# A change to a kernel

A Trainium2 kernel in raw Bass. Each change is traced through the code before it is run; then its result is given, and at the end why.

## The inputs

The reference program's inputs, by name, type and shape:

~~~text
L0_attn_a_x: float32 [8, 256, 256]
L0_attn_a_q_a_w: float32 [192, 256]
L0_attn_a_q_b_w: float32 [2048, 192]
L0_attn_a_kv_a_w: float32 [128, 256]
L0_attn_a_kv_b_w: float32 [3072, 64]
L0_attn_a_o_w: float32 [256, 2048]
L0_attn_b_wq: float32 [256, 16, 128]
L0_attn_b_wk: float32 [256, 16, 128]
L0_attn_b_wv: float32 [256, 16, 128]
L0_attn_b_wo: float32 [16, 128, 256]
L0_ffn_Wg: float32 [8, 256, 256]
L0_ffn_Wu: float32 [8, 256, 256]
L0_ffn_Wd: float32 [8, 256, 256]
L0_ffn_Wr: float32 [256, 8]
L0_ffn_temperature: float32 [1]
~~~

## The kernel

This version passes the check below. Parts that the changes do not touch are left out, as marked.

~~~python
from contextlib import ExitStack
import concourse.bass as bass
from concourse import mybir
import numpy as np
ALU = mybir.AluOpType
ACT = mybir.ActivationFunctionType
AX = mybir.AxisListType.X
F32 = mybir.dt.float32
F32R = mybir.dt.float32r
P = 128
B, T, D = 8, 256, 256
N = B * T
NT = N // P
KD = D // P
G = 512
NG = N // G
TG = G // P
BG = G // T
H = 16
HP = H // 2
# ... lines 21 to 34 left out
def norm_signals(nc, ctx, c, name):
    sem = lambda n: ctx.enter_context(nc.semaphore(f"{name}_{n}"))
    v = Core()
    v.moments, v.meanvar, v.shifted, v.rstd, v.normed = c.moments, c.meanvar, c.shifted, c.rstd, c.normed
    v.stats_done, v.var_done, v.rstd_done = sem("stats_done"), sem("var_done"), sem("rstd_done")
    v.normed_done, v.turned, v.hi_done, v.lo_done = sem("normed_done"), sem("turned"), sem("hi_done"), sem("lo_done")
    return v
def norm_stats(nc, c, v, dve, s):
    for i in range(TG):
        nc.vector.bn_stats(v.moments[:, i, :], c.x[:, s * TG + i, :]).then_inc(v.stats_done, 1)
    dve.wait_ge(v.stats_done, (2 * s + 1) * TG)
    for i in range(TG):
        nc.vector.bn_aggr(v.meanvar[:, s % 2, i, :], v.moments[:, i, :]).then_inc(v.stats_done, 1)
    dve.wait_ge(v.stats_done, (2 * s + 2) * TG)
    nc.vector.tensor_scalar(v.shifted[:, s % 2], v.meanvar[:, s % 2, :, 1], EPS, None, ALU.add).then_inc(v.var_done, 1)
# ... lines 50 to 56 left out
        ins = nc.vector.tensor_scalar(v.normed[:, i, :], c.x[:, s * TG + i, :], v.meanvar[:, s % 2, i, 0:1], v.rstd[:, s % 2, i:i + 1], ALU.subtract, ALU.mult)
# ... lines 58 to 74 left out
def matmul3(nc, out, left, right, start, stop):
    (lh, ll), (rh, rl) = left, right
    nc.tensor.matmul(out, ll, rh, start=start, stop=False)
    nc.tensor.matmul(out, lh, rl, start=False, stop=False)
    return nc.tensor.matmul(out, lh, rh, start=False, stop=stop)
def opening(nc, c, name, a, x, const, small, temperature, order, weights, stage, stage_in):
    with ExitStack() as ctx:
        sem = lambda n: ctx.enter_context(nc.semaphore(f"{name}_{n}"))
        sb = lambda n, s, d=F32: ctx.enter_context(nc.sbuf_tensor(f"{name}_{n}", s, d))
        small_in = sb("small_in", [P, KD, S_COLS])
        swapped = sb("swapped", [P, 2, G])
        x_in = [sem(f"x_in_{s}") for s in range(NG)]
        const_in, small_read, others_in, small_hi, small_lo = sem("const_in"), sem("small_read"), sem("others_in"), sem("small_hi"), sem("small_lo")
        half_set, wr_zero = sem("half_set"), sem("wr_zero")
        q1_ready, q2_ready, keys_ready = sem("q1_ready"), sem("q2_ready"), sem("keys_ready")
        q1_hi, q1_lo, q2_hi, q2_lo = sem("q1_hi"), sem("q1_lo"), sem("q2_hi"), sem("q2_lo")
        rope_read, swap_done, sin_done, rotated = sem("rope_read"), sem("swap_done"), sem("sin_done"), sem("rotated")
        keys_hi, keys_lo, turned, values_done = sem("keys_hi"), sem("keys_lo"), sem("turned"), sem("values_done")
        fold_ready, fold_hi = sem("fold_ready"), sem("fold_hi")
# ... lines 94 to 96 left out
        TURNED = lambda s: c.ps[:, 6 + s % 2, 0:TG * KVR]
        slot = lambda s: slice(s * G, (s + 1) * G)
        block = ctx.enter_context(nc.Block())
        @block.sync
        def _(sp):
            tiles = lambda s: slice(s * TG, (s + 1) * TG)
# ... lines 103 to 113 left out
        def _(pe):
# ... lines 115 to 118 left out
            def project(s, parts):
# ... lines 120 to 122 left out
                for m, out, read, count, ready in ((0, Q1, q1_lo, s, q1_ready), (1, Q2, q2_lo, s, q2_ready), (2, KEYS(s), swap_done, s - 1, keys_ready))[parts]:
                    after(pe, read, count)
                    col = slice(m * P, (m + 1) * P)
# ... lines 126 to 128 left out
            def turn_keys(s):
                pe.wait_ge(rope_read, s + 1)
                after(pe, values_done, s - 1)
                for i in range(TG):
                    t = s * TG + i
# ... lines 134 to 136 left out
            project(0, slice(0, 2))
            turn_rows(1)
            project(0, slice(2, 3))
            for s in range(1, NG):
                if s + 1 < NG:
                    turn_rows(s + 1)
                project(s, slice(0, 3))
# ... lines 144 to 146 left out
            for h, bank in ((0, Q1), (1, Q2)):
                fold_product(nc, bank, stage, h).then_inc(fold_ready, 1)
            turn_keys(NG - 1)
        @block.scalar
        def _(act):
# ... lines 152 to 156 left out
            def queries(s):
# ... lines 158 to 162 left out
                after(act, rotated, s - 1)
                swap_a(nc, KEYS(s), swapped[:, s % 2, :]).then_inc(swap_done, 1)
            def keys_values(s):
# ... lines 166 to 168 left out
                nc.scalar.copy(a.values[:, s * TG:(s + 1) * TG, :], TURNED(s).rearrange("p (t d) -> p t d", d=KVR)).then_inc(values_done, 1)
# ... lines 170 to 177 left out
            for h, bank in ((0, Q1), (1, Q2)):
                act.wait_ge(fold_ready, h + 1)
                fold_upper(nc, bank, stage, a.wh, h).then_inc(fold_hi, 1)
            keys_values(NG - 1)
        @block.vector
        def _(dve):
# ... lines 184 to 214 left out
            nc.vector.reciprocal(c.inv_temperature[:], c.temperature[:])
            for h, bank in ((0, Q1), (1, Q2)):
                dve.wait_ge(fold_hi, h + 1)
                fold_lower(nc, bank, stage, a.wh, a.wl, h)
# ... lines 219 to 221 left out
        def _(pool):
            def rotate(s):
                pool.wait_ge(swap_done, s + 1)
                after(pool, keys_lo, s - 1)
# ... lines 226 to 229 left out
                nc.gpsimd.tensor_tensor(a.keys[64:128, slot(s)], a.keys[64:128, slot(s)], swapped[64:128, s % 2, :], ALU.add).then_inc(rotated, 1)
# ... lines 231 to 244 left out
def fold_product(nc, bank, stage, h):
    r = slice(64 * h, 64 * h + 64)
    for m in range(2):
        ins = nc.tensor.matmul(bank[:, m * KVR:(m + 1) * KVR], stage[r, A_PASS + m * P:A_PASS + (m + 1) * P], stage[r, A_K:A_K + KVR], start=True, stop=True)
    return ins
def fold_parts(bank, stage, w, h):
    rot = stage[:, A_ROT:A_ROT + 4 * ROT].rearrange("p (m h d) -> p m h d", m=2, h=2)
    return ((w[:, :, h, 0:KVR], bank[:, 0:2 * KVR].rearrange("p (m d) -> p m d", m=2)), (w[:, :, h, KVR:P], rot[:, :, h]))
def fold_upper(nc, bank, stage, wh, h):
    for upper, source in fold_parts(bank, stage, wh, h):
        ins = nc.scalar.copy(upper, source)
    return ins
def fold_lower(nc, bank, stage, wh, wl, h):
    for (upper, source), (lower, _) in zip(fold_parts(bank, stage, wh, h), fold_parts(bank, stage, wl, h)):
        ins = nc.vector.tensor_tensor(lower, source, upper.bitcast(F32), ALU.subtract)
# ... lines 260 to 263 left out
ALL_ROWS, ROT_ROWS = slice(0, P), slice(64, P)
# ... lines 265 to 274 left out
def times_table(engine, c, out, src, rows, col):
    return engine.tensor_tensor(by_batch(out), by_batch(src), table(c, rows, col), ALU.mult)
def after(engine, semaphore, count):
    if not isinstance(count, int) or count > 0:
        engine.wait_ge(semaphore, count)
PAIRS = 4
def moved(it, s, j, by):
    at = PAIRS * s + j + by
    return it + at // (PAIRS * NG), at // PAIRS % NG, at % PAIRS
def attention_a(nc, c, name, a, weights, stage, stage_in, norm, ahead):
    with ExitStack() as ctx:
        sem = lambda n: ctx.enter_context(nc.semaphore(f"{name}_{n}"))
        sb = lambda n, s, d=F32: ctx.enter_context(nc.sbuf_tensor(f"{name}_{n}", s, d))
        wh, wl = a.wh, a.wl
        woh, wol = sb("woh", [P, D], F32R), sb("wol", [P, D], F32R)
# ... lines 290 to 292 left out
        negmax, total, inv = (sb(n, [P, PAIRS, 2]) for n in ("negmax", "total", "inv"))
        probs = sb("probs", [P, PAIRS, 2, T])
        probsT = sb("probsT", [P, 2, 2, T])
        mh, ml = sb("mh", [P, 2, G], F32R), sb("ml", [P, 2, G], F32R)
        fold_ready, fold_hi, fold_lo = sem("fold_ready"), sem("fold_hi"), sem("fold_lo")
        wo_ready, wo_hi, wo_lo = sem("wo_ready"), sem("wo_hi"), sem("wo_lo")
        proj_ready, rope_read, rotated, q_hi, q_lo = sem("proj_ready"), sem("rope_read"), sem("rotated"), sem("q_hi"), sem("q_lo")
        scores_ready, maxed, exp_done, inv_done, scaled = sem("scores_ready"), sem("maxed"), sem("exp_done"), sem("inv_done"), sem("scaled")
        turned, probsT_done, pv_done, mix_hi, mix_lo = sem("turned"), sem("probsT_done"), sem("pv_done"), sem("mix_hi"), sem("mix_lo")
        out_ready, out_added, swap_done, sin_done = sem("out_ready"), sem("out_added"), sem("swap_done"), sem("sin_done")
        S = lambda j: c.ps[:, j % 2, :]
# ... lines 304 to 306 left out
        OUT = c.ps[:, 7, :]
        folded_out = OUT[:, 0:D]
        LAST = (HP - 1, NG - 1, PAIRS - 1)
        slot_no = lambda it, s: it * NG + s
        pair_no = lambda it, s, j: (it * NG + s) * PAIRS + j
# ... lines 312 to 320 left out
        def _(pe):
            def fold_query(it, h):
                if h == 0:
                    pe.wait_ge(stage_in, 16 * (it + 1))
                after(pe, rope_read, 2 * NG * it + h - 1)
                after(pe, swap_done, 2 * NG * it + h - 1)
                fold_product(nc, PROJ(h), stage, h).then_inc(fold_ready, 1)
            def fold_output(it):
                after(pe, out_added, 2 * NG * it)
                for h in range(2):
                    ins = nc.tensor.matmul(folded_out[64 * h:64 * h + 64], stage[:, A_V + h * KVR:A_V + (h + 1) * KVR], stage[:, A_O + h * D:A_O + (h + 1) * D], start=True, stop=True)
                ins.then_inc(wo_ready, 1)
            def project(it, s, h):
                if s == 0:
                    after(pe, fold_lo, 2 * it + h - 1)
                after(pe, rope_read, 2 * slot_no(it, s) + h - 1)
                after(pe, swap_done, 2 * slot_no(it, s) + h - 1)
                g = slice(s * G, (s + 1) * G)
# ... lines 339 to 344 left out
            def scores(it, s, j):
                g = pair_no(it, s, j)
                h, b = j // 2, j % 2
                if b == 0:
                    pe.wait_ge(q_lo, 2 * slot_no(it, s) + h + 1)
                after(pe, exp_done, g - 1)
                keys = slice(s * G + b * T, s * G + (b + 1) * T)
                for q in range(2):
                    rows = slice(b * T + q * P, b * T + (q + 1) * P)
                    ins = matmul3(nc, S(j)[:, q * T:(q + 1) * T], (qh[:, s % 2, h, rows], ql[:, s % 2, h, rows]), (a.kh[:, keys], a.kl[:, keys]), True, True)
                ins.then_inc(scores_ready, 1)
            def turn(it, s, j):
                g = pair_no(it, s, j)
                pe.wait_ge(scaled, g + 1)
                after(pe, probsT_done, g)
                for q in range(2):
                    for k in range(2):
                        ins = nc.tensor.transpose(TURN[:, k * T + q * P:k * T + (q + 1) * P], probs[:, j, q, k * P:(k + 1) * P], c.ident)
                ins.then_inc(turned, 1)
            def mix(it, s, j):
                g = pair_no(it, s, j)
                h, b = j // 2, j % 2
                pe.wait_ge(probsT_done, g + 1)
                if j == 0:
                    after(pe, mix_lo, slot_no(it, s) - 1)
                for k in range(2):
                    ins = nc.tensor.matmul(MIX(s)[64 * h:64 * h + 64, b * T:(b + 1) * T], a.values[:, s * TG + b * 2 + k, :], probsT[:, j % 2, k, :], start=(k == 0), stop=(k == 1))
                ins.then_inc(pv_done, 1)
            def output(it, s, i, bank=OUT):
                n = slot_no(it, s)
                if i == 0:
                    pe.wait_ge(mix_lo, n + 1)
                    if s == 0:
                        pe.wait_ge(wo_lo, it + 1)
                if bank is OUT:
                    after(pe, out_added, 2 * n + i)
                else:
                    pe.wait_ge(exp_done, PAIRS * NG * HP)
                for t in range(2):
                    tok = slice((2 * i + t) * P, (2 * i + t + 1) * P)
                    ins = matmul3(nc, bank[:, t * D:(t + 1) * D], (mh[:, s % 2, tok], ml[:, s % 2, tok]), (woh[:], wol[:]), True, True)
                ins.then_inc(out_ready, 1)
            def step(it, s, j):
                first, last = it == 0 if isinstance(it, int) else False, it == HP - 1 if isinstance(it, int) else False
# ... lines 389 to 391 left out
                if not (first and s == 0 and j == 0):
                    mix(*moved(it, s, j, -1))
                if j == 0 and not (first and s <= 1):
                    output(*moved(it, s, 0, -2 * PAIRS)[:2], 1)
                if j == 2 and not (first and s == 0):
                    output(*moved(it, s, 0, -PAIRS)[:2], 0)
# ... lines 398 to 423 left out
            output(HP - 1, NG - 2, 1)
            norm_turn(nc, c, norm, pe, 1, norm_banks)
            output(HP - 1, NG - 1, 0, S(0))
            output(HP - 1, NG - 1, 1, S(1))
            norm_turn(nc, c, norm, pe, 2, norm_banks)
        @block.scalar
        def _(act):
# ... lines 431 to 433 left out
            def fold_output(it):
                act.wait_ge(wo_ready, it + 1)
                nc.scalar.copy(woh[:], folded_out).then_inc(wo_hi, 1)
            def swap(it, s, h):
                m = 2 * slot_no(it, s) + h
                act.wait_ge(rope_read, m + 1)
                after(act, rotated, m - 1)
                swap_a(nc, PROJ(h), swapped[:, h, :]).then_inc(swap_done, 1)
            def query_hi(it, s, h):
                n = slot_no(it, s)
                act.wait_ge(rotated, 2 * n + h + 1)
                after(act, scores_ready, PAIRS * (n - 2) + 2 * h + 2)
                nc.scalar.copy(qh[:, s % 2, h, :], raw[:, h, :]).then_inc(q_hi, 1)
            def exps(it, s, j):
                g = pair_no(it, s, j)
                act.wait_ge(maxed, g + 1)
                after(act, turned, g - PAIRS + 1)
                for q in range(2):
                    ins = nc.scalar.activation(probs[:, j, q, :], S(j)[:, q * T:(q + 1) * T], ACT.Exp, bias=negmax[:, j, q:q + 1], accum_out=total[:, j, q:q + 1])
                ins.then_inc(exp_done, 1)
            def take_turned(it, s, j):
                g = pair_no(it, s, j)
                act.wait_ge(turned, g + 1)
                after(act, pv_done, g - 1)
                nc.scalar.copy(probsT[:, j % 2].rearrange("p k t -> p (k t)"), TURN).then_inc(probsT_done, 1)
            def mixed_hi(it, s):
                n = slot_no(it, s)
                act.wait_ge(pv_done, PAIRS * (n + 1))
                after(act, out_ready, 2 * (n - 1))
                nc.scalar.copy(mh[:, s % 2, :], MIX(s)).then_inc(mix_hi, 1)
            def step(it, s, j):
                first, last = it == 0 if isinstance(it, int) else False, it == HP - 1 if isinstance(it, int) else False
# ... lines 466 to 468 left out
                if j == 1 and not (first and s == 0):
# ... lines 470 to 503 left out
        def _(dve):
# ... lines 505 to 507 left out
            def fold_output(it):
                dve.wait_ge(wo_hi, it + 1)
                nc.vector.tensor_tensor(wol[:], folded_out, woh[:].bitcast(F32), ALU.subtract).then_inc(wo_lo, 1)
            def rope(it, s, h):
                m = 2 * slot_no(it, s) + h
                dve.wait_ge(proj_ready, m + 1)
                after(dve, q_lo, m - 1)
                times_table(nc.vector, c, raw[:, h, :], PROJ(h), ALL_ROWS, C_COSA).then_inc(rope_read, 1)
            def row_max(it, s, j):
                dve.wait_ge(scores_ready, pair_no(it, s, j) + 1)
                nc.vector.tensor_reduce(negmax[:, j, :], S(j).rearrange("p (q t) -> p q t", q=2), AX, ALU.max, negate=True).then_inc(maxed, 1)
            def scale(it, s, j):
                g = pair_no(it, s, j)
                dve.wait_ge(exp_done, g + 1)
                nc.vector.reciprocal(inv[:, j, :], total[:, j, :]).then_inc(inv_done, 1)
                dve.wait_ge(inv_done, g + 1)
                for q in range(2):
                    ins = nc.vector.tensor_scalar(probs[:, j, q, :], probs[:, j, q, :], inv[:, j, q:q + 1], None, ALU.mult)
                ins.then_inc(scaled, 1)
            def mixed_lo(it, s):
                n = slot_no(it, s)
                dve.wait_ge(mix_hi, n + 1)
                nc.vector.tensor_tensor(ml[:, s % 2, :], MIX(s), mh[:, s % 2, :].bitcast(F32), ALU.subtract).then_inc(mix_lo, 1)
            def add_out(it, s, i, bank=OUT):
                dve.wait_ge(out_ready, 2 * slot_no(it, s) + i + 1)
                t = s * TG + 2 * i
                nc.vector.tensor_tensor(c.x[:, t:t + 2, :], bank.rearrange("p (t d) -> p t d", d=D), c.x[:, t:t + 2, :], ALU.add).then_inc(out_added, 1)
            def step(it, s, j):
                first, last = it == 0 if isinstance(it, int) else False, it == HP - 1 if isinstance(it, int) else False
                if j == 1 and not (first and s <= 1):
                    add_out(*moved(it, s, 0, -2 * PAIRS)[:2], 1)
                if not (last and s == NG - 1 and j >= 2):
                    row_max(*moved(it, s, j, 2))
                if not (last and s == NG - 1 and j == 3):
                    scale(*moved(it, s, j, 1))
# ... lines 543 to 548 left out
                if j == 3 and not (first and s == 0):
                    add_out(*moved(it, s, 0, -PAIRS)[:2], 0)
                if j == 1 and not (first and s == 0):
# ... lines 552 to 560 left out
            def normalise_stats(s):
                dve.wait_ge(out_added, 2 * slot_no(HP - 1, s) + 2)
# ... lines 563 to 571 left out
            scale(0, 0, 0)
# ... lines 573 to 577 left out
            add_out(HP - 1, NG - 2, 1)
# ... lines 579 to 582 left out
            add_out(HP - 1, NG - 1, 0, S(0))
            add_out(HP - 1, NG - 1, 1, S(1))
# ... lines 585 to 587 left out
        def _(pool):
            def finish_queries(n, s, h):
# ... lines 590 to 594 left out
                nc.gpsimd.tensor_tensor(rows, rows, other, ALU.add).then_inc(rotated, 1)
# ... lines 596 to 604 left out
def attention_b(nc, c, name, w_qkv, w_out, stage, wo_stage, stage_in, wo_in, own_norm, norm, ahead):
    W = T + P
    with ExitStack() as ctx:
        sem = lambda n: ctx.enter_context(nc.semaphore(f"{name}_{n}"))
        sb = lambda n, s, d=F32: ctx.enter_context(nc.sbuf_tensor(f"{name}_{n}", s, d))
        wh, wl = sb("wh", [P, 3, KD, 2 * P], F32R), sb("wl", [P, 3, KD, 2 * P], F32R)
        woh, wol = sb("woh", [P, 2, D], F32R), sb("wol", [P, 2, D], F32R)
# ... lines 612 to 625 stand in the diff
        PROJ = lambda i: c.ps[:, 3 + i % 2, :]
        MIX = lambda h: c.ps[:, 5 + h, :]
        OUT = c.ps[:, 7, :]
        span = [slice(0, P), slice(P, W)]
        flat = lambda w: w.rearrange("p a k d -> p (a k d)")
        parts = [slice(0, 2), slice(2, 3)]
        LAST = (HP - 1, NG - 1, PAIRS - 1)
        slot_no = lambda it, s: it * NG + s
        pair_no = lambda it, s, j: (it * NG + s) * PAIRS + j
        norm_banks = [PROJ(0), PROJ(1)]
        own_banks = [MIX(1), OUT]
# ... lines 637 to 646 left out
        def _(pe):
            def project(it, s, i):
                n = slot_no(it, s)
# ... lines 650 to 654 left out
                else:
                    after(pe, values_done, 2 * n + i - 1)
                col = slice((i // 2) * P, (i // 2) * P + P)
                g = slice(s * G, (s + 1) * G)
# ... lines 659 to 661 left out
            def project_values(it, s, i):
                n = slot_no(it, s)
# ... lines 664 to 667 left out
                for t in range(2):
                    tok = slice(s * G + (2 * i + t) * P, s * G + (2 * i + t + 1) * P)
                    for k in range(KD):
                        ins = matmul3(nc, PROJ(i)[:, t * 2 * P:(t + 1) * 2 * P], (c.xh[:, k, tok], c.xl[:, k, tok]), (wh[:, 2, k, :], wl[:, 2, k, :]), k == 0, k == KD - 1)
                ins.then_inc(vproj_ready, 1)
            def scores(it, s, j):
                g = pair_no(it, s, j)
                h, b = j // 2, j % 2
                if b == 0:
                    pe.wait_ge(rotated, 4 * slot_no(it, s) + 2 * h + 2)
                after(pe, maxed, g - 1)
                for q in range(2):
                    ins = nc.tensor.matmul(S(j)[:, span[q]], qk[:, s % 2, 2 * h, b * T + q * P:b * T + (q + 1) * P], qk[:, s % 2, 2 * h + 1, b * T:b * T + (q + 1) * P], start=True, stop=True)
# ... lines 681 to 687 stand in the diff
                ins.then_inc(turned, 1)
            def mix(it, s, j):
                n, g = slot_no(it, s), pair_no(it, s, j)
                h, b = j // 2, j % 2
                pe.wait_ge(probsT_done, g + 1)
                if j == 0:
                    pe.wait_ge(values_done, 2 * n + 2)
                if b == 0:
                    after(pe, mix_lo, 2 * n + h - 1)
                out = MIX(h)[:, b * T:(b + 1) * T]
# ... lines 698 to 717 stand in the diff
                if not (last and s == NG - 1 and j >= 2):
                    scores(*moved(it, s, j, 2))
                turn(it, s, j)
                if not (first and s == 0 and j == 0):
                    mix(*moved(it, s, j, -1))
                nxt = moved(it, s, 0, PAIRS)[:2]
                if j == 0 and not (last and s == NG - 1):
                    project(*nxt, 2)
# ... lines 726 to 736 stand in the diff
            def head_pair(it):
                for s in range(NG):
                    for j in range(PAIRS):
                        step(it, s, j)
            project(0, 0, 0)
            project(0, 0, 1)
# ... lines 743 to 749 left out
            project(0, 1, 1)
            scores(0, 0, 0)
            scores(0, 0, 1)
            pe.wait_ge(own_norm.lo_done, KD * NG)
            head_pair(0)
            with pe.Fori(1, HP - 1) as it:
# ... lines 756 to 765 stand in the diff
            def split_hi(it, part):
                act.wait_ge(stage_in, 16 * (it + 1))
                if part == 0:
                    after(act, proj_ready, 4 * NG * it)
                else:
                    after(act, vproj_ready, 2 * NG * it)
# ... lines 772 to 778 stand in the diff
                act.wait_ge(rope_read, m + 1)
                after(act, rotated, m - 1)
                swap_b(nc, PROJ(i), swapped[:, i % 2, :]).then_inc(swap_done, 1)
            def exps(it, s, j):
                g = pair_no(it, s, j)
                act.wait_ge(maxed, g + 1)
                for q in range(2):
                    ins = nc.scalar.activation(probs[:, j, span[q]], probs[:, j, span[q]], ACT.Exp, scale=-1.0, bias=negmax[:, j, q:q + 1], accum_out=total[:, j, q:q + 1])
                ins.then_inc(exp_done, 1)
            def take_turned(it, s, j):
                g = pair_no(it, s, j)
                act.wait_ge(turned, g + 1)
                after(act, pv_done, g - 1)
                nc.scalar.copy(probsT[:, j % 2, :], TURN).then_inc(probsT_done, 1)
            def take_values(it, s, i):
                n = slot_no(it, s)
                act.wait_ge(vproj_ready, 2 * n + i + 1)
                after(act, pv_done, PAIRS * (n - 1))
                nc.scalar.copy(values[:, s % 2, 2 * i:2 * i + 2, :], PROJ(i).rearrange("p (t d) -> p t d", t=2)).then_inc(values_done, 1)
# ... lines 798 to 804 stand in the diff
                take_turned(it, s, j)
                if not (last and s == NG - 1 and j >= 2):
                    exps(*moved(it, s, j, 2))
                if j == 0 and not (first and s == 0):
                    mixed_hi(*moved(it, s, 0, -PAIRS)[:2], 1)
                if j == 0 and not (last and s == NG - 1):
                    swap(*moved(it, s, 0, PAIRS)[:2], 2)
                    swap(*moved(it, s, 0, PAIRS)[:2], 3)
                if j == 2:
                    mixed_hi(it, s, 0)
                if j in (1, 2) and not (last and s == NG - 1):
                    take_values(*moved(it, s, 0, PAIRS)[:2], j - 1)
                if j == 3 and not (last and s >= NG - 2):
                    swap(*moved(it, s, 0, 2 * PAIRS)[:2], 0)
# ... lines 819 to 825 stand in the diff
            def head_pair(it):
                for s in range(NG):
                    for j in range(PAIRS):
                        step(it, s, j)
            split_hi(0, 0)
            split_hi(0, 1)
# ... lines 832 to 851 left out
        def _(dve):
# ... lines 853 to 855 left out
            def split_wo(it):
                dve.wait_ge(wo_hi, it + 1)
                nc.vector.tensor_tensor(wol[:], wo_stage[:], woh[:].bitcast(F32), ALU.subtract).then_inc(wo_lo, 1)
            def rope(it, s, i):
                m = 4 * slot_no(it, s) + i
                dve.wait_ge(proj_ready, m + 1)
                times_table(nc.vector, c, qk[:, s % 2, i, :], PROJ(i), ALL_ROWS, C_COSB).then_inc(rope_read, 1)
            def row_max(it, s, j):
                g = pair_no(it, s, j)
                after(dve, turned, g - PAIRS + 1)
                dve.wait_ge(scores_ready, g + 1)
                for q in range(2):
# ... lines 868 to 899 stand in the diff
                        rope(*moved(it, s, 0, PAIRS)[:2], 3)
                    if s == NG - 1 and not last:
                        split_lo(it + 1, 1)
                if j == 1 and not (first and s == 0):
                    mixed_lo(*moved(it, s, 0, -PAIRS)[:2], 1)
                if s == NG - 2 and not last and j == 2:
                    split_lo(it + 1, 0)
                if j == 3:
                    mixed_lo(it, s, 0)
                    if last and s >= 2:
                        norm_rows(nc, c, norm, dve, s - 2)
# ... lines 911 to 924 stand in the diff
                    for j in range(PAIRS):
                        step(it, s, j)
            norm_stats(nc, c, own_norm, dve, 2)
            split_lo(0, 0)
            norm_rows(nc, c, own_norm, dve, 2)
# ... lines 930 to 932 left out
                rope(0, 0, i)
            norm_lo(nc, c, own_norm, dve, 2, own_banks)
            norm_rows(nc, c, own_norm, dve, 3)
            norm_lo(nc, c, own_norm, dve, 3, own_banks)
            rope(0, 1, 0)
# ... lines 938 to 953 stand in the diff
        def _(pool):
            norm_rstd(nc, c, own_norm, pool, 2)
            norm_rstd(nc, c, own_norm, pool, 3)
            pool.wait_ge(own_norm.rstd_done, NG)
            with pool.Fori(0, HP) as it:
                for s in range(NG):
                    for i in range(4):
# ... lines 961 to 966 left out
                        nc.gpsimd.tensor_tensor(rows, rows, other, ALU.add).then_inc(rotated, 1)
            for s in range(NG):
                norm_rstd(nc, c, norm, pool, s)
def experts(nc, c, name, weights, stage, stage_in, own_norm, ahead=(), norm=None, result=None):
    with ExitStack() as ctx:
        sem = lambda n: ctx.enter_context(nc.semaphore(f"{name}_{n}"))
        sb = lambda n, s, d=F32: ctx.enter_context(nc.sbuf_tensor(f"{name}_{n}", s, d))
# ... lines 974 to 979 left out
        products_ready, flat_done, logits_ready = sem("products_ready"), sem("flat_done"), sem("logits_ready")
        chained, distances_exp = sem("chained"), sem("distances_exp")
# ... lines 982 to 985 left out
        w_hi, w_lo, col_done = sem("w_hi"), sem("w_lo"), sem("col_done")
        gated, silu_done, hid_done, hi_done, lo_done = sem("gated"), sem("silu_done"), sem("hid_done"), sem("hi_done"), sem("lo_done")
        out_ready, out_added, stored = sem("out_ready"), sem("out_added"), sem("stored")
        GATE = lambda m: c.ps[:, 2 * m, :]
        UP = lambda m: c.ps[:, 2 * m + 1, :]
        OUT = lambda i: c.ps[:, 4 + i, :].rearrange("p (t d) -> p t d", d=D)
# ... lines 992 to 998 left out
        def _(sp):
# ... lines 1000 to 1004 left out
            if result:
                out, stored = result
                for s in range(NG):
                    sp.wait_ge(out_added, 2 * (8 * (TURNS - 1) + 4 + s) + 2)
                    t = slice(s * TG, (s + 1) * TG)
# ... lines 1010 to 1018 left out
        def _(pe):
            def router_products():
                for s in range(NG):
# ... lines 1022 to 1025 left out
                    g = slice(s * G, (s + 1) * G)
# ... lines 1027 to 1035 left out
            def gate_up(it, e, s, first=False):
# ... lines 1037 to 1039 left out
                g = slice(s * G, (s + 1) * G)
                for m in range(2):
                    if not first:
                        pe.wait_ge(hid_done, 2 * n + m - 1)
                    f = slice(m * P, (m + 1) * P)
# ... lines 1045 to 1048 left out
            def down(it, e, s, first=False):
                n = 8 * it + 4 * e + s
                pe.wait_ge(lo_done, 2 * n + 2)
                if first:
                    pe.wait_ge(chained, 2)
                for i in range(2):
                    if not first:
                        pe.wait_ge(out_added, 2 * n + i - 1)
                    for t in range(2):
                        tok = slice((2 * i + t) * P, (2 * i + t + 1) * P)
                        for k in range(KD):
                            ins = matmul3(nc, OUT(i)[:, t, :], (hh[:, s % 2, k, tok], hl[:, s % 2, k, tok]), (wh[:, e, 2, k, :], wl[:, e, 2, k, :]), k == 0, k == KD - 1)
                    ins.then_inc(out_ready, 1)
            def turn(it, first, last):
                for e in range(2):
                    for s in range(NG):
# ... lines 1065 to 1067 left out
                        down(it, e, s, first and e == 0 and s == 0)
# ... lines 1069 to 1078 left out
        def _(act):
# ... lines 1080 to 1083 left out
            def router_exps():
                act.wait_ge(chained, 3)
                nc.scalar.activation(inh[:], z[:], ACT.Exp, scale=-1.0).then_inc(distances_exp, 1)
                act.wait_ge(chained, 7)
                nc.scalar.activation(near[:], dist[:], ACT.Exp, scale=-1.0 / 0.1)
                nc.scalar.activation(far[:], dist[:], ACT.Exp, scale=-1.0 / 0.3).then_inc(distances_exp, 1)
            def split_hi(it, e):
                act.wait_ge(stage_in[e], 16 * (it + 1))
                if not (isinstance(it, int) and it == 0):
                    act.wait_ge(out_ready, 2 * (8 * it + 4 * e - 4))
# ... lines 1094 to 1100 left out
            def hidden_hi(it, e, s, m):
                n = 8 * it + 4 * e + s
                act.wait_ge(hid_done, 2 * n + m + 1)
                if not (isinstance(it, int) and it == 0 and e == 0 and s < 2):
                    act.wait_ge(out_ready, 2 * (n - 1))
# ... lines 1106 to 1128 left out
        def _(dve):
            done = [0]
            def step(ins):
                done[0] += 1
                ins.then_inc(chained, 1)
                dve.wait_ge(chained, done[0])
            v = nc.vector
            row = lambda ap: ap[:].unsqueeze(2).to_broadcast([P, NT, E])
            def router_distances():
                dve.wait_ge(logits_ready, 1)
                step(v.tensor_copy(z[:], LOGITS[:, :, 0:E]))
                step(v.tensor_tensor(z[:], LOGITS[:, :, E:2 * E], z[:], ALU.add))
                step(v.tensor_scalar(z[:], z[:], c.inv_temperature[:, 0:1], None, ALU.mult))
                dve.wait_ge(distances_exp, 1)
                step(v.tensor_scalar(inh[:], inh[:], 1.0, None, ALU.add))
                step(v.reciprocal(inh[:], inh[:]))
                step(v.tensor_scalar(inh[:], inh[:], GOLDEN_CENTER, None, ALU.subtract))
                step(v.scalar_tensor_tensor(out=dist[:], in0=inh[:], scalar=-1.0, in1=inh[:], op0=ALU.mult, op1=ALU.max))
                step(v.tensor_scalar(lo_side[:], z[:], LOGIT_LOWER, None, ALU.is_ge))
                step(v.tensor_scalar(hi_side[:], z[:], 0.0, None, ALU.is_le))
                step(v.tensor_tensor(lo_side[:], lo_side[:], hi_side[:], ALU.mult))
                dve.wait_ge(distances_exp, 2)
                step(v.tensor_tensor(near[:], near[:], lo_side[:], ALU.mult))
                step(v.tensor_reduce(wsum[:], near[:], AX, ALU.add))
                step(v.tensor_scalar(none[:], wsum[:], 1e-8, None, ALU.is_lt))
            def pick(chosen, among):
                step(v.tensor_reduce(most[:], among[:], AX, ALU.max))
                step(v.tensor_tensor(place[:], among[:], row(most), ALU.is_equal))
                step(v.tensor_tensor(place[:], place[:], c.order[:].unsqueeze(1).to_broadcast([P, NT, E]), ALU.mult))
                step(v.tensor_reduce(most[:], place[:], AX, ALU.max))
                step(v.tensor_tensor(chosen[:], place[:], row(most), ALU.is_equal))
            def router_picks():
                pick(greatest, far)
                step(v.scalar_tensor_tensor(out=rest[:], in0=greatest[:], scalar=-4.0, in1=far[:], op0=ALU.mult, op1=ALU.add))
                pick(second, rest)
                step(v.tensor_tensor(greatest[:], greatest[:], second[:], ALU.add))
            def router_weights():
                step(v.tensor_tensor(part[:], far[:], greatest[:], ALU.mult))
                step(v.tensor_reduce(some[:], part[:], AX, ALU.add))
                step(v.tensor_scalar(some[:], some[:], 1e-8, None, ALU.max))
                step(v.reciprocal(some[:], some[:]))
                step(v.tensor_tensor(part[:], part[:], row(some), ALU.mult))
                step(v.tensor_tensor(part[:], part[:], row(none), ALU.mult))
                step(v.tensor_scalar(none[:], none[:], -1.0, 1.0, ALU.mult, ALU.add))
                step(v.tensor_tensor(near[:], near[:], row(none), ALU.mult))
                step(v.tensor_tensor(near[:], near[:], part[:], ALU.add))
                step(v.tensor_reduce(wsum[:], near[:], AX, ALU.add))
                step(v.tensor_scalar(wsum[:], wsum[:], 1e-8, None, ALU.max))
                step(v.reciprocal(wsum[:], wsum[:]))
                step(v.tensor_tensor(gate[:], near[:], row(wsum), ALU.mult))
# ... lines 1179 to 1181 left out
            def hidden_rows(it, e, s, m):
# ... lines 1183 to 1187 left out
                nc.vector.tensor_tensor(hidden[:, m, :], UP(m), silu[:, m, :], ALU.mult).then_inc(hid_done, 1)
# ... lines 1189 to 1192 left out
            def add_out(it, e, s):
                n = 8 * it + 4 * e + s
                if s == 0:
                    dve.wait_ge(col_done, 2 * it + e + 1)
                for i in range(2):
                    dve.wait_ge(out_ready, 2 * n + i + 1)
                    for t in range(2):
                        at = s * TG + 2 * i + t
                        ins = nc.vector.scalar_tensor_tensor(out=c.x[:, at, :], in0=OUT(i)[:, t, :], scalar=col[:, e, at:at + 1], in1=c.x[:, at, :], op0=ALU.mult, op1=ALU.add)
                    ins.then_inc(out_added, 1)
# ... lines 1203 to 1205 left out
            def normalise(s):
                dve.wait_ge(out_added, 2 * (8 * (TURNS - 1) + 4 + s) + 2)
                norm_stats(nc, c, norm, dve, s)
                norm_rows(nc, c, norm, dve, s)
            def turn(it, first, last):
                for e in range(2):
                    for s in range(NG):
# ... lines 1213 to 1220 left out
                        if first and e == 0 and s == 0:
                            router_picks()
                        if first and e == 0 and s == 1:
                            router_weights()
                            take_weights(0, 0)
                        if not (first and e == 0 and s == 0):
                            add_out(*((it, e, s - 1) if s else (it, 0, NG - 1) if e == 1 else (it - 1, 1, NG - 1)))
                        if s == 0 and not (first and e == 0):
# ... lines 1229 to 1239 left out
            add_out(TURNS - 1, 1, NG - 1)
            if norm:
                norm_lo(nc, c, norm, dve, 1, norm_banks)
def hybrid_kernel(nc, x, const, order, small, temperature, wa, wb_qkv, wb_out, wf, out):
    with ExitStack() as ctx:
        sb = lambda n, s, d=F32: ctx.enter_context(nc.sbuf_tensor(n, s, d))
        c = Core()
        c.x = sb("x", [P, NT, D])
# ... lines 1248 to 1254 left out
        c.minus_half = sb("minus_half", [P, TG])
        a_stage = sb("a_stage", [P, A_COLS])
        b_stage = sb("b_stage", [P, 3, KD, 2 * P])
        bo_stage = sb("bo_stage", [P, 2, D])
# ... lines 1259 to 1261 left out
        stored = [ctx.enter_context(nc.semaphore(f"stored_{s}")) for s in range(NG)]
        c.moments, c.meanvar = sb("moments", [P, TG, 6]), sb("meanvar", [P, 2, TG, 2])
        c.shifted, c.rstd = sb("shifted", [P, 2, TG]), sb("rstd", [P, 2, TG])
        c.normed = sb("normed", [P, TG, D])
        norm2, norm3, norm4 = (norm_signals(nc, ctx, c, n) for n in ("norm2", "norm3", "norm4"))
        c.ps = ctx.enter_context(nc.psum_tensor("ps", [P, 8, 512], F32))
# ... lines 1268 to 1279 left out
def constants():
# ... lines 1281 to 1292 left out
    mult = np.float32((1.0 / 128.0) ** 0.5)
    for r in (0, 64):
        const[r:r + 64, C_COSB:C_COSB + T] = np.cos(rad) * mult
    const[0:64, C_SINB:C_SINB + T] = -np.sin(rad) * mult
    const[64:128, C_SINB:C_SINB + T] = np.sin(rad) * mult
# ... lines 1298 to 1301 left out
def kernel(**inputs):
# ... lines 1303 to 1322 left out
    ow = w["L0_attn_a_o_w"].T.reshape(HP, 2, VD, D).transpose(0, 2, 1, 3).reshape(HP, P, 2 * D)
# ... lines 1324 to 1326 left out
    wb_out = _np.ascontiguousarray(w["L0_attn_b_wo"].reshape(HP, 2, P, D).transpose(0, 2, 1, 3))
# ... lines 1328 to 1330 left out
    arrays = {
        "x_in": _np.ascontiguousarray(w["L0_attn_a_x"]).reshape(N, D),
# ... lines 1333 to 1337 left out
    out = nc.dram_tensor("out_0", (N, D), _mybir.dt.float32, kind="ExternalOutput").ap()
    hybrid_kernel(nc, *args, out)
    r = _run(nc, [arrays], core_ids=[0])
    return r.results[0]["out_0"].reshape(B, T, D)
~~~

## The check

Each version is built for the chip and then run in the instruction-level simulator with its race detector on. The run must end, and the outputs must be finite and agree with the reference within bounds. A version can fail by a data race, a semaphore race, a deadlock, NaN or inf, wrong values, a read of memory that it has not written, or a refusal by the build. The simulator fills memory that was never written with NaN and refuses most reads of bytes that still belong to an earlier tile. The race detector takes semaphore waits and drains, with what follows from them, as order. Queue order serves between TensorE's matmuls and transposes, except in the row-tile case below; on another engine it does not order a compute instruction's write after an earlier compute instruction's read, whatever the distance. It also counts as data races, when nothing orders them, two engines on one PSUM bank and 32-partition quadrant, reads included; two matmuls from different row tiles of one tiling mode into one bank and quadrant; and two Pool instructions in which different Q7 cores both read or both write the same 16 partitions, the cores being counted from each operand's start partition. A wait on an engine's compute instruction covers its earlier compute instructions. Most reads of SBUF or PSUM bytes last written under another tensor's name are refused, padding included.

## Change 1, to the kernel above

~~~diff
--- before.py
+++ after.py
@@ -612,14 +612,15 @@
         qk = sb("qk", [P, 2, 4, G])
         swapped = sb("swapped", [P, 2, G])
         values = sb("values", [P, 2, TG, 2 * P])
-        negmax, total, inv = (sb(n, [P, PAIRS, 2]) for n in ("negmax", "total", "inv"))
+        negmax, total = (sb(n, [P, PAIRS, 2]) for n in ("negmax", "total"))
+        inv = sb("inv", [P, NG, PAIRS, 2])
         probs, probsT = sb("probs", [P, PAIRS, W]), sb("probsT", [P, 2, W])
         mh, ml = sb("mh", [P, 2, 2, G], F32R), sb("ml", [P, 2, 2, G], F32R)
         w_hi, w_lo, wo_hi, wo_lo = sem("w_hi"), sem("w_lo"), sem("wo_hi"), sem("wo_lo")
         proj_ready, rope_read, rotated, values_done = sem("proj_ready"), sem("rope_read"), sem("rotated"), sem("values_done")
-        scores_ready, maxed, exp_done, inv_done, scaled = sem("scores_ready"), sem("maxed"), sem("exp_done"), sem("inv_done"), sem("scaled")
+        scores_ready, maxed, exp_done, inv_done = sem("scores_ready"), sem("maxed"), sem("exp_done"), sem("inv_done")
         turned, probsT_done, pv_done, mix_hi, mix_lo = sem("turned"), sem("probsT_done"), sem("pv_done"), sem("mix_hi"), sem("mix_lo")
-        vproj_ready, out_ready, out_added = sem("vproj_ready"), sem("out_ready"), sem("out_added")
+        vproj_ready, out_ready, half_added, out_added = sem("vproj_ready"), sem("out_ready"), sem("half_added"), sem("out_added")
         swap_done, sin_done = sem("swap_done"), sem("sin_done")
         S = lambda j: c.ps[:, j % 2, :]
         TURN = c.ps[:, 2, 0:W]
@@ -681,7 +682,7 @@
                 ins.then_inc(scores_ready, 1)
             def turn(it, s, j):
                 g = pair_no(it, s, j)
-                pe.wait_ge(scaled, g + 1)
+                pe.wait_ge(exp_done, g + 1)
                 after(pe, probsT_done, g)
                 for i in range(3):
                     ins = nc.tensor.transpose(TURN[:, i * P:(i + 1) * P], probs[:, j, i * P:(i + 1) * P], c.ident)
@@ -698,20 +699,18 @@
                 v = lambda k: values[:, s % 2, 2 * b + k, h * P:(h + 1) * P]
                 nc.tensor.matmul(out, v(0), probsT[:, j % 2, 0:T], start=True, stop=False)
                 nc.tensor.matmul(out[:, P:T], v(1), probsT[:, j % 2, T:W], start=False, stop=True).then_inc(pv_done, 1)
-            def output(it, s, i, bank=OUT):
+            def output(it, s, t, bank=OUT, before=1):
                 n = slot_no(it, s)
-                if i == 0:
+                if t == 0:
                     pe.wait_ge(mix_lo, 2 * n + 2)
                     if s == 0:
                         pe.wait_ge(wo_lo, it + 1)
-                if bank is OUT:
-                    after(pe, out_added, 2 * n + i)
-                else:
+                if bank is not OUT:
                     pe.wait_ge(exp_done, PAIRS * NG * HP)
-                for t in range(2):
-                    tok = slice((2 * i + t) * P, (2 * i + t + 1) * P)
-                    for h in range(2):
-                        ins = matmul3(nc, bank[:, t * D:(t + 1) * D], (mh[:, s % 2, h, tok], ml[:, s % 2, h, tok]), (woh[:, h, :], wol[:, h, :]), h == 0, h == 1)
+                after(pe, out_added, TG * n + t + 1 - before)
+                tok = slice(t * P, (t + 1) * P)
+                for h in range(2):
+                    ins = matmul3(nc, bank[:, h * D:(h + 1) * D], (mh[:, s % 2, h, tok], ml[:, s % 2, h, tok]), (woh[:, h, :], wol[:, h, :]), True, True)
                 ins.then_inc(out_ready, 1)
             def step(it, s, j):
                 first, last = it == 0 if isinstance(it, int) else False, it == HP - 1 if isinstance(it, int) else False
@@ -726,11 +725,15 @@
                     project(*nxt, 3)
                 if j in (1, 2) and not (last and s == NG - 1):
                     project_values(*nxt, j - 1)
-                if j >= 2 and not (first and s == 0) and not (last and s == NG - 1 and j == 3):
+                if j >= 2 and not (first and s == 0):
                     output(*moved(it, s, 0, -PAIRS)[:2], j - 2)
+                if j == 0 and not (first and s <= 1):
+                    output(*moved(it, s, 0, -2 * PAIRS)[:2], 3)
                 if j == 3 and not (last and s >= NG - 2):
                     project(*moved(it, s, 0, 2 * PAIRS)[:2], 0)
                     project(*moved(it, s, 0, 2 * PAIRS)[:2], 1)
+                if j == 3 and not (first and s == 0):
+                    output(*moved(it, s, 0, -PAIRS)[:2], 2)
                 if last and s == 3 and j == 0:
                     pe.wait_ge(values_done, 2 * NG * HP)
                     norm_turn(nc, c, norm, pe, 0, norm_banks)
@@ -756,10 +759,12 @@
                 head_pair(it)
             head_pair(HP - 1)
             mix(*LAST)
-            output(HP - 1, NG - 2, 1)
+            output(HP - 1, NG - 2, 3, S(0), 3)
             norm_turn(nc, c, norm, pe, 1, norm_banks)
-            output(HP - 1, NG - 1, 0, S(0))
-            output(HP - 1, NG - 1, 1, S(1))
+            output(HP - 1, NG - 1, 0, S(1), 3)
+            output(HP - 1, NG - 1, 1, OUT, 3)
+            output(HP - 1, NG - 1, 2, S(0), 3)
+            output(HP - 1, NG - 1, 3, S(1), 3)
             norm_turn(nc, c, norm, pe, 2, norm_banks)
         @block.scalar
         def _(act):
@@ -772,7 +777,7 @@
                 nc.scalar.copy(flat(wh[:, parts[part]]), flat(stage[:, parts[part]])).then_inc(w_hi, 1)
             def split_wo(it):
                 act.wait_ge(wo_in, 16 * (it + 1))
-                after(act, out_ready, 2 * NG * it)
+                after(act, out_ready, TG * NG * it)
                 nc.scalar.copy(woh[:], wo_stage[:]).then_inc(wo_hi, 1)
             def swap(it, s, i):
                 m = 4 * slot_no(it, s) + i
@@ -798,7 +803,7 @@
             def mixed_hi(it, s, h):
                 n = slot_no(it, s)
                 act.wait_ge(pv_done, PAIRS * n + 2 * h + 2)
-                after(act, out_ready, 2 * (n - 1))
+                after(act, out_ready, TG * (n - 1))
                 nc.scalar.copy(mh[:, s % 2, h, :], MIX(h)).then_inc(mix_hi, 1)
             def step(it, s, j):
                 first, last = it == 0 if isinstance(it, int) else False, it == HP - 1 if isinstance(it, int) else False
@@ -819,7 +824,7 @@
                     swap(*moved(it, s, 0, 2 * PAIRS)[:2], 1)
                 if s == NG - 2 and not last and j in (1, 3):
                     split_hi(it + 1, j // 2)
-                if s == 0 and j == 3:
+                if s == 1 and j == 0:
                     split_wo(it)
                 if last and s == 3 and j == 0:
                     norm_hi(nc, c, norm, act, 0, norm_banks)
@@ -868,32 +873,31 @@
                     mask = c.const[:, C_MASK + (1 - q) * P:C_MASK + 2 * P]
                     ins = nc.vector.tensor_tensor_reduce(out=probs[:, j, span[q]], in0=S(j)[:, span[q]], in1=mask, scale=-1.0, scalar=3e38, op0=ALU.add, op1=ALU.min, accum_out=negmax[:, j, q:q + 1])
                 ins.then_inc(maxed, 1)
-            def scale(it, s, j):
-                g = pair_no(it, s, j)
-                dve.wait_ge(exp_done, g + 1)
-                nc.vector.reciprocal(inv[:, j, :], total[:, j, :]).then_inc(inv_done, 1)
-                dve.wait_ge(inv_done, g + 1)
-                for q in range(2):
-                    ins = nc.vector.tensor_scalar(probs[:, j, span[q]], probs[:, j, span[q]], inv[:, j, q:q + 1], None, ALU.mult)
-                ins.then_inc(scaled, 1)
+            def invert(it, s, j):
+                dve.wait_ge(exp_done, pair_no(it, s, j) + 1)
+                nc.vector.reciprocal(inv[:, s, j, :], total[:, j, :]).then_inc(inv_done, 1)
             def mixed_lo(it, s, h):
                 n = slot_no(it, s)
                 dve.wait_ge(mix_hi, 2 * n + h + 1)
                 nc.vector.tensor_tensor(ml[:, s % 2, h, :], MIX(h), mh[:, s % 2, h, :].bitcast(F32), ALU.subtract).then_inc(mix_lo, 1)
-            def add_out(it, s, i, bank=OUT):
-                dve.wait_ge(out_ready, 2 * slot_no(it, s) + i + 1)
-                t = s * TG + 2 * i
-                nc.vector.tensor_tensor(c.x[:, t:t + 2, :], bank.rearrange("p (t d) -> p t d", d=D), c.x[:, t:t + 2, :], ALU.add).then_inc(out_added, 1)
+            def add_out(it, s, t, bank=OUT):
+                u, at = TG * slot_no(it, s) + t, s * TG + t
+                dve.wait_ge(out_ready, u + 1)
+                dve.wait_ge(inv_done, PAIRS * (slot_no(it, s) + 1))
+                for h, done in ((0, half_added), (1, out_added)):
+                    if h == 1:
+                        dve.wait_ge(half_added, u + 1)
+                    nc.vector.scalar_tensor_tensor(out=c.x[:, at, :], in0=bank[:, h * D:(h + 1) * D], scalar=inv[:, s, 2 * h + t // 2, t % 2:t % 2 + 1], in1=c.x[:, at, :], op0=ALU.mult, op1=ALU.add).then_inc(done, 1)
             def step(it, s, j):
                 first, last = it == 0 if isinstance(it, int) else False, it == HP - 1 if isinstance(it, int) else False
                 if not (last and s == NG - 1 and j == 3):
-                    scale(*moved(it, s, j, 1))
-                if j == 0 and not (first and s <= 1):
-                    add_out(*moved(it, s, 0, -2 * PAIRS)[:2], 1)
-                if j == 3 and not (first and s == 0):
-                    add_out(*moved(it, s, 0, -PAIRS)[:2], 0)
+                    invert(*moved(it, s, j, 1))
                 if not (last and s == NG - 1 and j >= 2):
                     row_max(*moved(it, s, j, 2))
+                if j >= 2 and not (first and s == 0):
+                    add_out(*moved(it, s, 0, -PAIRS)[:2], j - 2)
+                if j <= 1 and not (first and s <= 1):
+                    add_out(*moved(it, s, 0, -2 * PAIRS)[:2], j + 2)
                 if j == 0:
                     if not (last and s == NG - 1):
                         rope(*moved(it, s, 0, PAIRS)[:2], 2)
@@ -911,14 +915,14 @@
                     if not (last and s >= NG - 2):
                         rope(*moved(it, s, 0, 2 * PAIRS)[:2], 0)
                         rope(*moved(it, s, 0, 2 * PAIRS)[:2], 1)
-                if s == 1 and j == 0:
+                if s == 1 and j == 1:
                     split_wo(it)
-                if last and (s, j) in ((2, 1), (3, 1)):
+                if last and (s, j) in ((2, 2), (3, 2)):
                     normalise_stats(s - 2)
                 if last and s == 3 and j == 1:
                     norm_lo(nc, c, norm, dve, 0, norm_banks)
             def normalise_stats(s):
-                dve.wait_ge(out_added, 2 * slot_no(HP - 1, s) + 2)
+                dve.wait_ge(out_added, TG * slot_no(HP - 1, s) + TG)
                 norm_stats(nc, c, norm, dve, s)
             def head_pair(it):
                 for s in range(NG):
@@ -938,16 +942,19 @@
             rope(0, 1, 1)
             row_max(0, 0, 0)
             row_max(0, 0, 1)
-            scale(0, 0, 0)
+            invert(0, 0, 0)
             for it in range(HP):
                 head_pair(it)
             mixed_lo(HP - 1, NG - 1, 1)
-            add_out(HP - 1, NG - 2, 1)
+            add_out(HP - 1, NG - 2, 2)
+            add_out(HP - 1, NG - 2, 3, S(0))
             normalise_stats(NG - 2)
             norm_lo(nc, c, norm, dve, 1, norm_banks)
             norm_rows(nc, c, norm, dve, NG - 2)
-            add_out(HP - 1, NG - 1, 0, S(0))
-            add_out(HP - 1, NG - 1, 1, S(1))
+            add_out(HP - 1, NG - 1, 0, S(1))
+            add_out(HP - 1, NG - 1, 1, OUT)
+            add_out(HP - 1, NG - 1, 2, S(0))
+            add_out(HP - 1, NG - 1, 3, S(1))
             normalise_stats(NG - 1)
             norm_lo(nc, c, norm, dve, NG - 2, norm_banks)
         @block.gpsimd
~~~

### Trace

**Step 1. Hunks in order.**
- Buffers: `inv` becomes `[P, NG, PAIRS, 2]` (32 to 128 bytes per partition). `scaled` goes and `half_added` comes.
- PE `turn`: waits on `exp_done` instead of `scaled`.
- PE `output`: one token tile `t` per call. Head h goes to columns `h*D:(h+1)*D` of one bank, and a new count `TG*n + t + 1 - before` guards it.
- PE `step`: t=0 at j=2, t=1 and t=2 at j=3, t=3 at j=0 two slots later.
- PE tail: tiles rotate over OUT, S(0), S(1) with `before=3`.
- ACT: `split_wo` and `mixed_hi` count in TG; `split_wo` moves to s=1, j=0.
- DVE: `scale` becomes `invert`; `add_out` does two `scalar_tensor_tensor` per tile. Order in `step`, `split_wo`, the normalise points and the tail change.

**Step 2. Is the arithmetic the same?** Pair j is head j//2, batch j%2. Tile t holds batch t//2, query half t%2. The scalar is `inv[:, s, 2 * h + t // 2, t % 2:t % 2 + 1]`, the matching pair and half. Token rows are the output's partitions, so a [P, 1] scalar scales each token. Head sums no longer accumulate in PSUM; two multiply-adds into `c.x` sum them. The weights are exponentials of at most 1, and the hi/lo split is relative, so precision holds.

**Step 3. PSUM bits of the two groups.** Each head's `matmul3(..., True, True)` opens with start, and h=1 starts in the same bank as h=0. The Trainium skill on PSUM says such a start clears bits over the bank but not data, and h=0 has no matmul left to add. The two 256-column halves fill the bank's 512 fp32 exactly.

**Step 4. Operands.** `scalar_tensor_tensor` has in0 in PSUM, in1 and the scalar in SBUF, out in SBUF, all from partition 0. One PSUM tensor input is allowed. `reciprocal` writes `[P, 2]` fp32. The extra 96 bytes are small and the full sum cannot be formed.

**Step 5. The removed `scaled`: what did it order?** First, `turn(g)` reads `probs[:, j]`, last written by `exps(g)`; `exp_done >= g+1` covers it. DVE no longer touches `probs` after the exponentials. `row_max(g+4)` waits `turned >= g+1`, so the rewrite follows the transposes.

Second, `total[:, j]` is read by `invert(g)` and rewritten by `exps(g+4)`. ACT waits `maxed >= g+5`. DVE issues `invert(g)` in step g-1 and `row_max(g+4)` in step g+2, and a wait on the later instruction covers the earlier one. That pair is ordered.

**Step 6. `inv` on DVE itself.** Read after write: `add_out` waits `inv_done >= 4*(slot+1)`. For slot 0 that is 4; the prologue inverts pair 0 and steps 0, 1, 2 invert pairs 1 to 3, all before `add_out(0,0,0)` at s=1, j=2. The total is 1 + 127 = 128, which the last slot needs; invert of the last pair is at s=3, j=2.

Write after read, which queue order does not give: `add_out(it,0,3)` reads `inv[:, 0]` at s=2, j=1. `invert(it+1,0,0)` is at s=3, j=3. Between them `add_out(it,1,0)` waits `half_added >= u+1` on a later DVE instruction, which covers the read. Other slots have the same spacing.

**Step 7. `c.x` and `half_added`.** Within a tile, h=1 waits `half_added >= u+1` before it reads and rewrites what h=0 wrote. DVE runs t=0, 1 at slot n+1 (j=2, 3) and t=2, 3 at slot n+2 (j=0, 1), so u rises by one. The next head pair returns 16 units later, with waits between. Statistics wait `out_added` for all four tiles.

**Step 8. OUT between PE and DVE.** With `before=1`, PE waits `out_added >= u`, the finish of the previous tile's second head; that covers its first. DVE reads after `out_ready >= u+1`. PE order t0, t1, t2, then t3 matches DVE's order.

**Step 9. Does t=2 in the step of t=1 deadlock?** PE at slot n+1, j=3 issues scores, turn, mix, output t=1, two projections, then t=2, which waits for DVE's `add_out` t=1 in its own j=3 step. Ahead of that DVE has `invert(n+2,0)`, fed by ACT's j=2 step, and `row_max(n+2,1)`, fed by the scores at the head of PE's step. `add_out` itself needs only t=1. The closing ropes follow it.

For t=3 at j=0, PE needs `add_out` t=2 in DVE's j=0 step, which precedes ropes 2 and 3. DVE needs `exps(n+2,1)` from ACT's j=3 step and the scores from the head of PE's step. Projections 2 and 3 need the banks of i=0, 1, whose rope and swap were in the preceding j=3 steps. The omitted wait lines of `project` cannot be read. No cycle appears.

**Step 10. `split_wo`.** ACT at s=1, j=0 waits `out_ready >= 16*it`; unit 16*it-1 is tile 3 of the previous pair's slot 3, issued by PE at s=1, j=0. Its needs were met in step 9, and ACT's swaps stand before the wait. DVE splits at j=1, and PE's first use is at s=1, j=2 behind `wo_lo >= it+1`. The old weights' readers are all counted.

**Step 11. `mh`/`ml` reuse.** `mixed_hi(n, h)` waits `out_ready >= 4*(n-1)`, that is all tiles through slot n-2, whose last is issued at PE slot n, j=0. The first half is written at ACT slot n, j=2. No cycle, and `ml` follows through `mix_hi`.

**Step 12. Tail.** The units are 122 (OUT), 123 S(0), 124 S(1), 125 OUT, 126 S(0), 127 S(1). With `before=3`, unit 125 waits `out_added >= 123`, so unit 122 is read; 126 waits 124, 127 waits 125. Units 123 and 124 wait `exp_done >= 128`, which implies `maxed` 128, so S is free.

DVE's banks match in order. `normalise_stats(2)` needs unit 123, whose output precedes `norm_turn` 1. Before unit 127 PE waits for `add_out` of unit 124, which follows `norm_lo` 1 and `norm_rows` 2; PE has by then issued `norm_turn` 1. The left-out norm helper and ACT tail lines are not visible, but the order of norm calls is kept.

**Step 13. Normalise points.** In the last pair, slot 0's tile 3 is added at (2,1) and statistics come at (2,2), before `norm_rows` at (2,3). Slot 1 has (3,1), (3,2), (3,3).

**Step 14. Weighing.** No fault was found. The riskiest new access is the second multiply-add on `c.x` with `inv`; `dve.wait_ge(half_added, u + 1)` closes it, and the same wait on later tiles orders the rewrite of `inv`. Remaining doubt lies in unseen lines that might still count `out_ready` or `out_added` in twos. The forecast is a pass.

Verdict before the run: it passes the check (chance of passing: 87 in 100).

### Result

The version passed the check. It also gave the right result on a Trainium2 chip.

## Why change 1 passed

A near version deadlocked:

~~~text
DeadlockException: Deadlock detected!
simulate(): machine quiescent with 15 timeline(s) still parked — deadlock:
  Core 0: ACT waits for PE, PE waits for ACT.
  The program has branches, so an instruction said to be still to come may never run.
  Core 0: ACT is stuck at I-8358 (TensorCopy, kernel.py:780): ab_out_ready (Sem226) is 15 and must be >= 16. PE I-6815 (Matmult, kernel.py:79) adds 1 on each pass of its loop, and PE is stuck in that loop at I-6995; 37 more instructions would add to it.
  Core 0: PE is stuck at I-6995 (Matmult, kernel.py:688): ab_probsT_done (Sem221) is 20 and must be >= 21. ACT I-8248 (TensorCopy, kernel.py:796
~~~

From that version to this one:

~~~diff
--- before.py
+++ after.py
@@ -728,9 +728,11 @@
                 if j >= 2 and not (first and s == 0):
                     output(*moved(it, s, 0, -PAIRS)[:2], j - 2)
-                if j <= 1 and not (first and s <= 1):
-                    output(*moved(it, s, 0, -2 * PAIRS)[:2], j + 2)
+                if j == 0 and not (first and s <= 1):
+                    output(*moved(it, s, 0, -2 * PAIRS)[:2], 3)
                 if j == 3 and not (last and s >= NG - 2):
                     project(*moved(it, s, 0, 2 * PAIRS)[:2], 0)
                     project(*moved(it, s, 0, 2 * PAIRS)[:2], 1)
+                if j == 3 and not (first and s == 0):
+                    output(*moved(it, s, 0, -PAIRS)[:2], 2)
                 if last and s == 3 and j == 0:
                     pe.wait_ge(values_done, 2 * NG * HP)
@@ -758,5 +760,4 @@
             head_pair(HP - 1)
             mix(*LAST)
-            output(HP - 1, NG - 2, 2)
             output(HP - 1, NG - 2, 3, S(0), 3)
             norm_turn(nc, c, norm, pe, 1, norm_banks)
@@ -824,5 +825,5 @@
                 if s == NG - 2 and not last and j in (1, 3):
                     split_hi(it + 1, j // 2)
-                if s == 0 and j == 3:
+                if s == 1 and j == 0:
                     split_wo(it)
                 if last and s == 3 and j == 0:
@@ -915,5 +916,5 @@
                         rope(*moved(it, s, 0, 2 * PAIRS)[:2], 0)
                         rope(*moved(it, s, 0, 2 * PAIRS)[:2], 1)
-                if s == 1 and j == 0:
+                if s == 1 and j == 1:
                     split_wo(it)
                 if last and (s, j) in ((2, 2), (3, 2)):
~~~

The riskiest place is ACT's `split_wo`, which waits `after(act, out_ready, TG * NG * it)`, 16 at `it` = 1. The sixteenth increment is tile 3 of slot 3.

In the near version PE issues that tile at slot 5, j = 1, through `if j <= 1`, after `turn`. There `after(pe, probsT_done, g)` has g = 5*4 + 1 = 21. The twenty-first `probsT_done` comes from `take_turned` of pair 20, in ACT's slot 5, j = 0 step. ACT stands earlier, in slot 4, at `if s == 0 and j == 3:`, waiting for 16. The message shows this cycle: `ab_out_ready` 15 of 16 and `ab_probsT_done` 20 of 21.

Here ACT splits at `if s == 1 and j == 0:`, after `take_turned(it, s, j)` of pair 20. PE issues tile 3 at j = 0, where the `turn` and `mix` of that step need only `probsT_done` 20, which pair 19 supplies. Tile 3 also waits for `out_added` 15; tile 2 of that slot now comes at j = 3 of slot 4, and DVE adds it at j = 0 of slot 5, as in the near version.

The deciding rule comes from the code: each engine's stream is in order, so an increment must not lie behind a wait that depends on it. Either move alone: not run.

The trace in hindsight. The forecast was right. Steps 9 and 10 decided it: tile 3 of the previous pair's slot 3 is issued at s = 1, j = 0, and its needs can be met there. Step 12's kept order of norm calls holds for the tail alone: in the last pair `norm_lo` 0 at (3, 1) now precedes the statistics of slot 1 at (3, 2).

There is a gap: neither step checks `probsT_done`, the semaphore on which the near version's PE stuck. Recounted, PE's j = 0 step of slot 5 needs 20, which ACT has posted before `split_wo`. Step 14 ranked the `half_added` wait above this order.

Steps 9 and 12 left hidden wait lines of `project`, the norm helper and ACT's tail open, and step 14 feared unseen counts in twos. The pass settles these for the simulator, and the correct chip run is a separate result.

To carry over. When a change splits an accumulation into more increments and moves them between steps, find the step that posts the last increment that each waiting engine needs. Then check that no wait ahead of it in the posting engine's stream depends on an instruction behind the waiter.
